# A change to a kernel

A Trainium2 kernel in raw Bass. Each change is traced through the code before it is run; then its result is given, and at the end why.

## The inputs

From the reference program:

~~~python
kernel_name = 'mk_macaron_d1_jaxref_r8_beb9ea'
_drawn_inputs = setup_inputs
def setup_inputs(seed: int=0):
    np.random.seed(seed)
    _w = jnp.asarray
    def _L0_attn_setup():
        import jax, jax.numpy as jnp
        import numpy as np
        D_MODEL = 128
        N_HEAD = 16
        HEAD_DIM = D_MODEL // N_HEAD
        EPS = 1e-06
        B, T = (4, 128)
        def _eml(x, agg, eps=EPS):
            return jnp.log(jnp.abs(x) + eps) - jnp.log(agg + eps)
        def _split_heads(t):
            b, s, _ = t.shape
            return t.reshape(b, s, N_HEAD, HEAD_DIM).transpose(0, 2, 1, 3)
        key = jax.random.key(seed)
        k0, k1, k2, k3 = jax.random.split(key, 4)
        x = jax.random.normal(k0, (B, T, D_MODEL), dtype=jnp.float32)
        bound = 0.1 / np.sqrt(D_MODEL)
        w_qkv = jax.random.uniform(k1, (3 * D_MODEL, D_MODEL), jnp.float32, -bound, bound)
        w_ky = jax.random.uniform(k2, (D_MODEL, D_MODEL), jnp.float32, -bound, bound)
        w_proj = jax.random.uniform(k3, (D_MODEL, D_MODEL), jnp.float32, -bound, bound)
        return {'x': x, 'w_qkv': w_qkv, 'w_ky': w_ky, 'w_proj': w_proj}
    _L0_attn_in = _L0_attn_setup()
    def _L0_ffn_setup():
        import jax, jax.numpy as jnp
        import numpy as np
        S, N, D, F, E = (256, 8, 128, 512, 8)
        STD = 0.02
        key = jax.random.key(seed)
        ks = jax.random.split(key, 5)
        x = jax.random.normal(ks[0], (S, N, D), dtype=jnp.float32)
        Wg = jax.random.normal(ks[1], (E, D), dtype=jnp.float32) * STD
        W1 = jax.random.normal(ks[2], (E, F, D), dtype=jnp.float32) * STD
        b1 = jnp.zeros((E, F), dtype=jnp.float32)
        W2 = jax.random.normal(ks[3], (E, D, F), dtype=jnp.float32) * STD
        b2 = jnp.zeros((E, D), dtype=jnp.float32)
        return {'x': x, 'Wg': Wg, 'W1': W1, 'b1': b1, 'W2': W2, 'b2': b2}
    _L0_ffn_in = _L0_ffn_setup()
    _d = {'L0_attn_x': _L0_attn_in['x'], 'L0_attn_w_qkv': _L0_attn_in['w_qkv'], 'L0_attn_w_ky': _L0_attn_in['w_ky'], 'L0_attn_w_proj': _L0_attn_in['w_proj'], 'L0_ffn_Wg': _L0_ffn_in['Wg'], 'L0_ffn_W1': _L0_ffn_in['W1'], 'L0_ffn_b1': _L0_ffn_in['b1'], 'L0_ffn_W2': _L0_ffn_in['W2'], 'L0_ffn_b2': _L0_ffn_in['b2']}
    _x0 = _d['L0_attn_x']
    _d['L0_attn_x'] = jax.random.normal(jax.random.fold_in(jax.random.key(seed), 1), (4, 512, 128), dtype=_x0.dtype)
    del _x0
    return _d
def setup_inputs(seed=0):
    import zlib
    import numpy as np
    out = dict(_drawn_inputs(seed))
    spreads = {'L0_ffn_b1': (0.0, 0.8), 'L0_ffn_b2': (0.0, 0.457)}
    factors = {'L0_attn_w_qkv': 8.0,
     'L0_attn_w_ky': 8.0,
     'L0_attn_w_proj': 8.0,
     'L0_ffn_Wg': 2.965,
     'L0_ffn_W1': 5.925,
     'L0_ffn_W2': 5.367}
    for name, (base, spread) in spreads.items():
        noise = np.random.default_rng([zlib.crc32(name.encode()), seed]).standard_normal(out[name].shape)
        drawn = base * np.exp(spread * noise) if base else spread * noise
        out[name] = jnp.asarray(drawn.astype(out[name].dtype))
    for name, factor in factors.items():
        out[name] = (out[name] * factor).astype(out[name].dtype)
    return out
~~~

## The kernel

This version passes the check below. Parts that the changes do not touch are left out, as marked.

~~~python
import numpy as np
import concourse.bass as bass
from concourse import mybir
from contextlib import ExitStack
P = 128
NT = 16
NB, TB = 4, 4
SEQ = TB * P
E, F = 8, 512
FC = F // P
W1_W = F + FC
RING = 4
FETCHED, FASTER = 4, 7
NS = NT + E - 1
H, HD = 16, 8
HP = H // 2
# ... lines 17 to 26 left out
MASKED = -3.0e4
STEPS = NB * HP
LAG = HP + 4
SEG_J = ((0,), (3, 1), (2,))
SEG_N = (512, 512, 256)
# ... lines 32 to 38 left out
SLOTS = (slice(0, 2), slice(2, 4), slice(4, 6))
TWO_SLOTS = LAG
AV_BANK = 6
QV_BANK = 6
WEIGH_TILES = (0, 1, 3, 2)
AO_COL = 256
J_OFF = {0: 0, 3: 512, 1: 640, 2: 1024}
HEAD_W = 1280
STACK_DMAS = 16 * PRODUCTS
A_AT = HP - 1
R_AT = A_AT + 1
Q_AT = R_AT + 1
C_AT = LAG + HP - 1
V_AT = C_AT + 1
N_AT = LAG + HP + 1
T_AT = N_AT + 1
P_AT = T_AT + 1
X_AT = P_AT + 1
END_STEP = (NB - 1) * HP + X_AT + 2
LN_PARTS = ((0, 0, 2), (0, 2, 4), (1, 0, 1), (1, 1, 4), (2, 0, 3), (2, 3, 4))
PROJECTIONS = ((0, 0), (1, 0), (2, 0), (0, 1), (1, 1), (2, 1), (0, 2), (0, 3), (1, 2), (1, 3), (2, 2), (2, 3))
STACKS = ((0, 1), (1, 2), (2, 3), (3, 4), (4, 5), (5, 6), (6, 8), (8, 10), (10, 12))
FIRST_PROJECTIONS = 3
FIRST_ROWS = 2
LN_EARLY = (NB - 1) * HP + N_AT
TURN_AT = ((NB - 1) * HP + Q_AT + 8, (NB - 1) * HP + Q_AT + 9, STEPS + LAG - 1, (NB - 1) * HP + X_AT)
MIDDLE = (1, 2)
ROUTE_TILES = ((0, 8), (8, 16)), ((0, 8), (8, 16))
SCORE_BANKS, RANK_BANKS, INDEX_BANK, COEF_BANK = ((2, 3), (3, 2)), ((4, 5), (5, 4)), 2, 3
DVE_ROWS = ((0, 5), (5, 10), (10, 14))
POOL_ROWS = ((14, 15), (15, 16))
TURN_BANK = ((0, 1, 0, 1), (0, 1, 0, 7), (7, 7, 0, 1))
def part_no(r, i):
    return r * len(ROUTE_TILES[0]) + i + 1
def leaving(v):
    return v - 3 if v % 2 == 1 and 0 <= v - 3 < STEPS else None
def fills_before(s):
    return 3 * min(s, STEPS) + 3 * max(0, min(s - LAG, STEPS))
def a_fill(s, g):
# ... lines 78 to 83 stand in the diff
    return b_fill(v, 2) if v < STEPS else fills_before(v + LAG)
HEADS_IN = {ao_fill(v): leaving(v) + 2 for v in range(STEPS + 3) if leaving(v) is not None}
def build(nc, x_in, wattn_in, wg_in, w1_in, w2_in, b2_in, out):
    f32, bf16, u32, i32 = mybir.dt.float32, mybir.dt.bfloat16, mybir.dt.uint32, mybir.dt.int32
    ALU, ACT, AX = mybir.AluOpType, mybir.ActivationFunctionType, mybir.AxisListType.X
    ds = bass.ds
    ctx = ExitStack()
    with ctx:
        def sb(name, shape, dt=f32):
            return ctx.enter_context(nc.sbuf_tensor(name, shape, dt))
        def sem(name):
            return ctx.enter_context(nc.semaphore(name))
        X = sb("X", [P, NT, P])
        R1 = sb("R1", [P, 8192])
        W1 = R1[:, 0:RING * W1_W].rearrange("p (r n) -> p r n", r=RING)
        W2 = R1[:, RING * W1_W:RING * W1_W + E * F]
        XN2 = R1[:, 0:2048].rearrange("p (n d) -> p n d", n=NT)
        XNT2 = R1[:, 2048:4096]
        REM = R1[:, 4096:5120].rearrange("p (r n) -> p r n", r=2)
        WB = R1[:, 0:5120].rearrange("p (r n) -> p r n", r=2)
        QP3 = R1[:, 5120:5888].bitcast(bf16).rearrange("p (t n) -> p t n", t=TERMS)
        AOT = R1[:, 5888:6400]
        AO = R1[:, 6400:6976].rearrange("p (i h c) -> p i h c", i=TB, h=H)
        NUM = R1[:, 6976:7488].rearrange("p (i h c) -> p i h c", i=TB, h=H)
        OT = R1[:, 7488:8000]
        QREM = OT
        stats = R1[:, 8000:8096].rearrange("p (n s) -> p n s", n=NT)
        mv = R1[:, 8096:8128].rearrange("p (n s) -> p n s", n=NT)
        lnt = R1[:, 8128:8192].rearrange("p (k n) -> p k n", k=4)
        R2 = sb("R2", [P, 4608])
        R2W = R2[:, :].rearrange("p (r n) -> p r n", r=3)[:, 0:3:2, 0:HEAD_W]
        VS = R2[:, HEAD_W:1536].rearrange("p (k h c) -> p k h c", k=2, h=H)
        R2B = R2[:, :].bitcast(bf16).rearrange("p (r t n) -> p r t n", r=3, t=TERMS)
        R3 = sb("R3", [P, 24576])
        stacks = R3[:, :].bitcast(bf16).rearrange("p (s q n) -> p s q n", s=3, q=HP)
        QS, YS, KS = stacks[:, 0], stacks[:, 1], stacks[:, 2]
# ... lines 120 to 179 left out
        agg = sb("agg", [P, TB, 2, STEPS])
# ... lines 181 to 186 left out
        PS = ctx.enter_context(nc.psum_tensor("PS", [P, 8, 512], f32))
# ... lines 188 to 220 left out
        s_ex = sem("exp_scores")
        s_oh = sem("onehot_ready")
        s_rk = sem("ranks_ready")
        s_pos = sem("positions_ready")
        s_xl = [sem(f"sorted_rows_{t}_loaded") for t in range(NT)]
        s_px = sem("sorted_rows_transposed")
        s_vx = sem("sorted_rows_t_copied")
        s_up = sem("up_done")
        s_h = sem("gelu_done")
        s_dn = sem("down_done")
        s_tc = sem("tile_onehot_coefficients_ready")
        s_cf = sem("slot_coefficients_summed")
        s_y = sem("y_copied")
        s_xd = sem("x_scattered_back")
        s_xg = [sem(f"x_{b}_reloaded") for b in range(NB)]
        s_xr = sem("residual_ready")
        s_pj = sem("projection_done")
        s_hi = sem("first_term_ready")
        s_rem = sem("remainder_ready")
        s_lo = sem("terms_ready")
        s_mid = sem("second_term_ready")
        s_stk = [sem(f"stack_{i}_written") for i in range(len(STACKS))]
        s_stk0 = [sem(f"stack_{i}_first_half_written") for i in range(2)]
        s_wh = sem("half_wise_weights_ready")
        s_qv = sem("qv_done")
        s_qc = sem("q_copied")
        s_vc = sem("v_copied")
        s_pa = sem("ly_ready")
        s_e = sem("exp_summed")
        s_qsc = sem("q_scaled")
        s_qt = sem("scaled_q_transposed")
        s_qhi = sem("scaled_q_first_term")
        s_qrem = sem("scaled_q_remainder")
        s_qmid = sem("scaled_q_second_term")
        s_qlo = sem("scaled_q_terms_ready")
# ... lines 256 to 261 stand in the diff
        s_aotp = sem("av_transposed")
        s_ao = sem("av_copied")
        s_cv = sem("v_prefix_done")
        s_vs1 = sem("sums_of_two_value_tiles_ready")
        s_vs = sem("sums_of_value_tiles_ready")
        s_pool = sem("pool_chain")
        s_apre = sem("agg_sums_ready")
        s_arec = sem("agg_reciprocals_ready")
        s_dpre = sem("last_denominator_part_ready")
        s_den = sem("denominators_summed")
        s_linv = sem("last_inverse_deviation_begun")
        s_drec = sem("denominator_reciprocal_ready")
        s_ck = sem("ck_ready")
        s_vp = sem("v_prefix_scaled")
        s_num = sem("attn_out_ready")
        s_sum = sem("last_attn_out_summed")
        s_ot = sem("attn_out_transposed")
        s_otc = sem("attn_out_t_copied")
        s_pr = sem("attn_projected")
        s_out = sem("output_stored")
        aggf = agg[:, :, :, :].rearrange("p i par s -> p (i par s)")
        WCOL = (0, 2, 3)
        def weights(v):
            return (WB[:, 0].rearrange("p (r n) -> p r n", r=2), WB[:, 1].rearrange("p (r n) -> p r n", r=2),
                    R2W)[v % 3]
        def stack_rows(t):
            return slice(t, P, PRODUCTS)
        def spread(a, axis, n):
            shape = list(a.shape)
            shape[axis] = n
            return a.broadcast_to(shape)
        def ckf(b):
            return ck[:, b % 2, :, :].rearrange("p i h -> p (i h)")
        block = ctx.enter_context(nc.Block())
        def rows_of(terms, term):
            return [t for t in range(len(terms)) if terms[t] == term]
        @block.sync
        def _(sp):
# ... lines 300 to 347 left out
            def scaled_q_stack(b):
                if b == 1:
                    sp.wait_ge(s_stk[6], STACK_DMAS)
                if b >= 2:
                    sp.wait_ge(s_pb, 6 * HP * (b - 1))
# ... lines 353 to 378 left out
            sp.wait_ge(s_pb, 6 * STEPS)
# ... lines 380 to 383 left out
            sp.wait_ge(s_aotp, STEPS // 2)
# ... lines 385 to 394 left out
        def _(pool):
# ... lines 396 to 398 left out
            pool.affine_select(out=ident[:, :], in_=ident[:, :], compare_op=ALU.not_equal, fill=1.0,
                               base=0, pattern=[[-1, P]], channel_multiplier=1).then_inc(s_c, 1)
            ok = dict(allow_small_or_imprecise_dtypes=True)
            pool.iota(em8[:, :], [[1, E]], base=-E, channel_multiplier=0, **ok).then_inc(s_c0, 1)
# ... lines 403 to 405 left out
            pool.affine_select(out=utri[:, :], in_=utri[:, :], compare_op=ALU.is_gt, fill=0.0,
                               base=0, pattern=[[1, P]], channel_multiplier=-1).then_inc(s_c, 1)
            pool.iota(j128[:, :], [[P, NT]], base=0, channel_multiplier=0, **ok).then_inc(s_c0, 1)
            pool.iota(rows[:, :], [[1, P]], base=0, channel_multiplier=0, **ok).then_inc(s_c0, 1)
            pool.iota(lower8[:, :, :], [[1, E], [-1, E]], base=0, channel_multiplier=0, **ok)\
                .then_inc(s_c0, 1)
            pool.iota(slot_no[:, :], [[1, NS]], base=0, channel_multiplier=0, **ok).then_inc(s_c0, 1)
            pool.iota(number[:, :], [[1, 1]], base=0, channel_multiplier=1, **ok).then_inc(s_c0, 1)
            pool.iota(bound[:, :, :], [[P, NS], [-P, E]], base=P - 1, channel_multiplier=0, **ok)\
                .then_inc(s_c0, 1)
            pool.wait_ge(s_c0, 11)
            pool.affine_select(out=bound[:, :, :], in_=bound[:, :, :], compare_op=ALU.is_ge, fill=4.0 * NT * P,
                               base=NT - 2, pattern=[[-1, NS], [1, E]], channel_multiplier=0).then_inc(s_c0, 1)
# ... lines 419 to 421 left out
            pool.iota(seen[:, :], [[P, TB]], base=1, channel_multiplier=1, **ok).then_inc(s_c0, 1)
# ... lines 423 to 426 left out
            pool.affine_select(out=tri[:, :], in_=tri[:, :], compare_op=ALU.is_ge, fill=0.0,
                               base=0, pattern=[[1, P]], channel_multiplier=-1).then_inc(s_c, 1)
            for at in (SEQ - P, SEQ):
                pool.affine_select(out=MA[:, at:at + P], in_=MA[:, at:at + P], compare_op=ALU.is_ge,
                                   fill=MASKED, base=0, pattern=[[-1, P]], channel_multiplier=1)\
                    .then_inc(s_c, 1)
            for at in (0, P):
                pool.affine_select(out=MB[:, at:at + P], in_=MB[:, at:at + P], compare_op=ALU.is_ge,
                                   fill=0, base=0, pattern=[[1, P]], channel_multiplier=-1)\
# ... lines 436 to 453 left out
            def slot_experts(r):
# ... lines 455 to 457 left out
                link(pool.tensor_scalar(mapm, mapm, 0.0, None, ALU.is_ge))
# ... lines 459 to 553 left out
                else:
                    pool.wait_ge(s_cv, b)
                of = [V[:, b * TB + i, :, 0:HD] for i in range(3)]
                pool.tensor_tensor(VS[:, 0], of[0], of[1], ALU.add).then_inc(s_vs1, 1)
                pool.wait_ge(s_vs1, b + 1)
                pool.tensor_tensor(VS[:, 1], VS[:, 0], of[2], ALU.add).then_inc(s_vs, 1)
            def key_counts(b):
                pool.wait_ge(s_ck, b + 1)
                if b:
                    pool.wait_ge(s_num, b)
                den = rt[:, 5, :]
                seen_h = spread(seen[:, :].rearrange("p (n o) -> p n o", o=1), 2, H)
                link(pool.tensor_tensor(den.rearrange("p (i h) -> p i h", i=TB), ck[:, b % 2, :, :],
                                        seen_h, ALU.mult))
                if b == NB - 1:
                    pool.tensor_scalar(den, den, EPS, None, ALU.add).then_inc(s_dpre, 1)
                else:
                    link(pool.tensor_scalar(den, den, EPS, None, ALU.add))
            def scaled_q_terms(b):
                pool.wait_ge(s_qrem, b + 1)
                if b:
                    pool.wait_ge(s_qps, STACK_DMAS * b)
                pool.tensor_copy(QP3[:, 1, :], QREM).then_inc(s_qmid, 1)
                pool.wait_ge(s_qmid, b + 1)
                pool.tensor_tensor(QP3[:, 2, :], QREM, QP3[:, 1, :], ALU.subtract).then_inc(s_qlo, 1)
            def normalise(b):
                aof = AO.rearrange("p i h c -> p (i h) c")
                numf = NUM.rearrange("p i h c -> p (i h) c")
                pool.wait_ge(s_vp, b + 1)
                pool.wait_ge(s_ao, HP * (b + 1))
                if b == NB - 1:
                    pool.tensor_tensor(numf, numf, aof[:, :, 0:HD], ALU.add).then_inc(s_sum, 1)
                    return
                den = rt[:, 5, :]
                pool.tensor_tensor(den, den, aof[:, :, HD], ALU.add).then_inc(s_den, 1)
                link(pool.tensor_tensor(numf, numf, aof[:, :, 0:HD], ALU.add))
# ... lines 590 to 596 stand in the diff
                        agg_sums(b)
                    if at == R_AT:
                        scale_q(b)
                    if at == Q_AT:
                        scaled_q_terms(b)
                    if at == C_AT - 5:
                        value_sums(b)
                    if at == V_AT:
                        key_counts(b)
                    if at == N_AT:
                        normalise(b)
                m = s - 1 + FIRST_PROJECTIONS
                if s == 1:
                    second_term(2)
                    third_term(2)
                if 0 < s < A_AT:
                    second_term(m)
                    third_term(m)
                elif s == A_AT:
                    second_term(m)
                elif s == R_AT:
                    third_term(m - 1)
                    second_term(m)
                elif s == Q_AT:
                    third_term(m - 1)
                    second_term(m)
                    third_term(m)
                for b in range(NB):
                    if s - b * HP == Q_AT:
                        query_part(b)
            last_inverse(1, (NB - 1) * TB)
            pool.wait_ge(s_pa, TB * STEPS)
            scaled_differences(1)
            slot_experts(1)
            row_onehots(1)
            gather(1)
            scatter_back(1)
        @block.scalar
        def _(act):
# ... lines 636 to 639 left out
            def deviations(part):
                _, b0, b1 = LN_PARTS[part]
                act.wait_ge(s_var, part + 1)
# ... lines 643 to 718 left out
                    act.dma_start(YS[stack_rows(t), 0:HP // 2, 0:SEQ], SP3[0][0:P // 2, term, SEQ:2 * SEQ])\
                        .then_inc(s_stk0[1], 16)
            deviations(2)
            copy_xnt(1, 0, 1, XNT2)
            first_term(0)
            deviations(3)
            first_term(1)
            for m in range(2):
                second_term(m)
            first_keys(0, s_hi)
            first_keys(1, s_mid)
            copy_xnt(1, 1, 3, XNT2)
            tables(EXP_AND_LN)
            def after(s):
                if s == 0:
                    for t in range(FIRST_ROWS):
                        q_rows(t)
                    first_term(2)
                if s == 2:
                    copy_xnt(1, 3, 4, XNT2)
                if s + FIRST_PROJECTIONS < len(PROJECTIONS):
                    first_term(s + FIRST_PROJECTIONS)
                if FIRST_ROWS <= s < NT // 2:
                    q_rows(s)
                for b in range(NB):
                    if s == b * HP + T_AT:
                        act.wait_ge(s_ot, b + 1)
                        act.wait_ge(s_qlo, min(b + 2, NB))
                        act.activation(OT, PS[:, 7, :], ACT.Copy).then_inc(s_otc, 1)
            def exponentials(s, g):
                act.wait_ge(s_read, a_fill(s, g) + 1)
                for i, at in Y_TILES[g]:
                    for par in range(2):
                        e = CL[g][:, par, at:at + (i + 1) * P]
                        act.activation(e, e, ACT.Exp, scale=SCALE,
# ... lines 754 to 762 stand in the diff
                act.activation(QP3[:, 0, :], PS[:, 7, :], ACT.Copy).then_inc(s_qhi, 1)
            def av_out(v):
                act.wait_ge(s_av, TB * (v // 2 + 1))
                if v == 0:
                    act.wait_ge(s_stk[7], STACK_DMAS)
                else:
                    act.wait_ge(s_aotp, v // 2)
                act.activation(AOT, PS[:, AV_BANK, :], ACT.Copy).then_inc(s_aot, 1)
            for s in range(END_STEP):
# ... lines 772 to 777 stand in the diff
                    av_out(leaving(v))
                if LAG <= s <= STEPS:
                    exponentials(s - 1, 2)
                if 0 <= v < STEPS:
                    logs(v, 0)
                for b in MIDDLE:
                    if s - b * HP == Q_AT + 1:
                        scaled_q(b)
                if s < STEPS:
                    exponentials(s, 0)
                    exponentials(s, 1)
                if s < LAG - 1:
                    exponentials(s, 2)
                after(s)
                for b in range(2):
                    if s == TURN_AT[b]:
                        copy_xnt(2, b, b + 1, XNT1)
                if s == TURN_AT[2] + 1:
                    copy_xnt(2, 2, 3, XNT1)
                if s == LN_EARLY:
                    deviations(4)
                if s == LN_EARLY + 1:
                    normal_rows(0, 6, 3)
            copy_xnt(2, 3, 4, XNT1)
            deviations(5)
            tables(EXP_AND_LN)
            normal_rows(6, 12, 3)
            normal_rows(12, 16, 4)
            ffn(1)
        @block.vector
        def _(dve):
            done = [0]
            def mark(ins, times=1):
                done[0] += times
                ins.then_inc(s_dve, 1)
            def settle():
# ... lines 814 to 823 left out
            def variance(part):
                _, b0, b1 = LN_PARTS[part]
# ... lines 826 to 828 left out
            def inverse(part):
                k, b0, b1 = LN_PARTS[part]
                var, std, inv, tmp = (lnt[:, j, b0 * TB:b1 * TB] for j in range(4))
                dve.wait_ge(s_std, part + 1)
# ... lines 833 to 840 left out
            def deviation(part):
                variance(part)
                inverse(part)
            def normal_rows(part, xn):
                _, b0, b1 = LN_PARTS[part]
# ... lines 846 to 848 left out
            def layer_norm(part, xn):
                deviation(part)
                normal_rows(part, xn)
# ... lines 852 to 861 left out
            def route_scores(r, i):
                n0, n1 = ROUTE_TILES[r][i]
                n, part = n1 - n0, part_no(r, i)
# ... lines 865 to 869 left out
                dve.wait_ge(s_sc, part)
                link(dve.reduce_max(mx_, scores, axis=AX))
                dve.tensor_tensor(sh_, scores, over_e(mx_), ALU.subtract).then_inc(s_sh, 1)
                dve.wait_ge(s_sh, part)
                dve.wait_ge(s_c, 3)
                link(dve.scalar_tensor_tensor(out=cand_, in0=sh_, scalar=0.0, in1=over_n(em8[:, :], n),
                                              op0=ALU.is_ge, op1=ALU.mult))
# ... lines 877 to 998 left out
                u, c = m // 2, m % 2
                dve.wait_ge(s_mid, m + 1)
                dve.tensor_tensor(SP3[u][:, 2, c * SEQ:(c + 1) * SEQ], REM[:, c, :],
                                  SP3[u][:, 1, c * SEQ:(c + 1) * SEQ], ALU.subtract).then_inc(s_lo, 1)
            reloaded(0)
            layer_norm(2, XN2)
            for b in range(1, NB):
                reloaded(b)
            variance(3)
            remainder(0)
            inverse(3)
            remainder(1)
            for m in range(2):
                last_term(m)
            normal_rows(3, XN2)
            def clip_scores(s, g):
                n = Y_N[g]
                dve.wait_ge(s_pa, 6 * s + 2 * (g + 1))
                if s:
                    dve.wait_ge(s_e, 8 * (s - 1) + Y_EXPS[g])
                mask = MA[:, Y_MASK[g]:Y_MASK[g] + n].rearrange("p (o n) -> p o n", o=1)
                dve.scalar_tensor_tensor(
                    out=CL[g][:, :, :], in0=PS[:, SLOTS[slot(a_fill(s, g))], 0:n], scalar=-CLIP,
                    in1=spread(mask, 1, 2), op0=ALU.max, op1=ALU.min).then_inc(s_read, 1)
            def abs_scores(v, g):
                n, at = SEG_N[g], 512 * g
                dve.wait_ge(s_pb, 6 * v + 2 * (g + 1))
                if v == 2 and g == 0:
                    for i in (2, 3, 4, 5, 8):
                        dve.wait_ge(s_stk[i], STACK_DMAS)
                elif v >= 3:
                    dve.wait_ge(s_av, TB * ((v - 3) // 2) + (1, 3, 4)[g])
                mask = MB[:, SEG_MASK[g]:SEG_MASK[g] + n].rearrange("p (o n) -> p o n", o=1)
                dve.tensor_tensor(
                    weights(v)[:, :, at:at + n].bitcast(i32),
                    PS[:, SLOTS[slot(b_fill(v, g))], 0:n].bitcast(i32),
                    spread(mask, 1, 2), ALU.bitwise_and).then_inc(s_read, 1)
            def heads_out(v):
                dve.wait_ge(s_aotp, v // 2 + 1)
                w = 2 * (HD + 1)
                bank = 2 * slot(ao_fill(v + 3))
                for par in range(2):
                    at = v % HP * (HD + 1) + par * HP * (HD + 1)
                    dve.tensor_copy(
                        AO.rearrange("p i h c -> p i (h c)")[:, :, at:at + w],
                        PS[:, bank, AO_COL:AO_COL + TB * 2 * w].rearrange("p (i r) -> p i r", i=TB)
                        [:, :, par * w:(par + 1) * w]).then_inc(s_ao, 1)
            def v_prefix(b):
                dve.wait_ge(s_cv, b + 1)
                dve.wait_ge(s_ck, b + 1)
                if b:
                    dve.wait_ge(s_ot, b)
                dve.tensor_tensor(NUM.rearrange("p i h c -> p (i h) c"),
                                  PS[:, 7, :].rearrange("p (h c) -> p h c", c=HD),
                                  over_e(ckf(b), HD), ALU.mult).then_inc(s_vp, 1)
            def scaled_q_terms(b):
                if b not in MIDDLE:
                    dve.wait_ge(s_qt, b + 1)
                    if b:
                        dve.wait_ge(s_qps, STACK_DMAS * b)
                    dve.tensor_copy(QP3[:, 0, :], PS[:, 7, :]).then_inc(s_qhi, 1)
                dve.wait_ge(s_qhi, b + 1)
                dve.tensor_tensor(QREM, PS[:, 7, :], QP3[:, 0, :], ALU.subtract).then_inc(s_qrem, 1)
            def after(s):
                for b in range(NB):
                    at = s - b * HP
                    if at == R_AT:
                        dve.wait_ge(s_apre, b + 1)
                        dve.reciprocal(rt[:, 0:2, :], rt[:, 0:2, :]).then_inc(s_arec, 1)
                    if at == Q_AT and b not in MIDDLE:
                        scaled_q_terms(b)
                m = s - 1 + FIRST_PROJECTIONS
                if s == 1:
                    remainder(2)
                    dve.wait_ge(s_c, 9)
                    for t in range(FIRST_ROWS):
                        v_rows(t)
                if s and m < len(PROJECTIONS):
# ... lines 1077 to 1079 left out
                for b in range(NB):
                    at = s - b * HP
                    if at == V_AT:
                        v_prefix(b)
                    if b == NB - 1 and at == N_AT:
                        dve.wait_ge(s_dpre, 1)
                        dve.wait_ge(s_ao, HP * NB)
                        den = rt[:, 5, :]
                        link(dve.tensor_tensor(den, den, AO.rearrange("p i h c -> p (i h) c")[:, :, HD],
                                               ALU.add))
                        dve.reciprocal(den, den).then_inc(s_drec, 1)
                        numf = NUM.rearrange("p i h c -> p (i h) c")
                        dve.wait_ge(s_sum, 1)
                        dve.wait_ge(s_drec, NB)
                        dve.tensor_tensor(numf, numf, over_e(den, HD), ALU.mult).then_inc(s_num, 1)
                    if b and at == X_AT:
                        residual(b)
                        moments(b)
            def residual(b):
                dve.wait_ge(s_pr, b + 1)
                xb = X[:, b * TB:(b + 1) * TB, :]
                dve.tensor_tensor(xb, PS[:, 7, :].rearrange("p (n d) -> p n d", n=TB), xb,
                                  ALU.add).then_inc(s_xr, 1)
                dve.wait_ge(s_xr, b + 1)
            def between(s, g):
                for b in range(NB):
                    at = s - b * HP
                    if g == 0 and at == N_AT + 1 and b < NB - 1:
                        dve.wait_ge(s_den, b + 1)
                        dve.reciprocal(rt[:, 5, :], rt[:, 5, :]).then_inc(s_drec, 1)
                    if b == 0 and at == X_AT + 1:
                        if g == 0:
                            residual(b)
                        if g == 1:
                            moments(b)
                    if b in MIDDLE and g == 1 and at == Q_AT + 1:
                        scaled_q_terms(b)
            for s in range(END_STEP):
                v = s - LAG
# ... lines 1119 to 1125 stand in the diff
                    if s < STEPS:
                        clip_scores(s, g)
                    between(s, g)
                after(s)
                if s == LN_EARLY - 1:
                    variance(4)
                if s == LN_EARLY:
                    inverse(4)
                    route_scores(1, 0)
            variance(5)
            route_ranks(1, 0)
            dve.wait_ge(s_std, 6)
            dve.reciprocal(lnt[:, 2, (NB - 1) * TB:], lnt[:, 1, (NB - 1) * TB:]).then_inc(s_linv, 1)
            route_scores(1, 1)
            route_ranks(1, 1)
            ffn(1)
        @block.tensor
        def _(pe):
            def turn(k, g):
                if k == 0:
                    pe.wait_ge(s_x[g], 16)
                if k == 2:
                    pe.wait_ge(s_xr, g + 1)
                if g >= 2 and k < 2:
                    pe.wait_ge(s_xnt, NB * k + g - 1)
                for j in range(TB):
                    n = g * TB + j
                    if k == 1:
                        pe.wait_ge(s_xn, NT + n + 1)
                    last = pe.transpose(PS[:, TURN_BANK[k][g], j * P:(j + 1) * P],
                                        (XN2 if k == 1 else X)[:, n, :], ident[:, :])
                last.then_inc(s_tp, 1)
            def gate(r, i, n0, n1):
                for n in range(n0, n1):
                    if n % TB == 0:
                        pe.wait_ge(s_xnt, 2 * NB * r + n // TB + 1)
# ... lines 1162 to 1231 left out
            def ffn(r):
# ... lines 1233 to 1238 left out
                for s in range(NS + 1):
                    before = e
# ... lines 1241 to 1248 left out
                    else:
                        down(r, s - 1, before)
# ... lines 1251 to 1264 left out
            def project(m):
                which, b = PROJECTIONS[m]
                if m >= 2:
                    pe.wait_ge(s_hi, m - 1)
                    pe.wait_ge(s_rem, m - 1)
                if b == NB - 1:
                    pe.wait_ge(s_xnt, 2 * NB)
                pe.matmul(PS[:, PJ_BANK + m % 2, :], WH[:, m, :] if m < 2 else WA[:, WCOL[which], :],
                          XNT2[:, b * SEQ:(b + 1) * SEQ], start=True, stop=True).then_inc(s_pj, 1)
            def q_v_rows(t):
                if t >= 2:
                    pe.wait_ge(s_qc, t - 1)
                    pe.wait_ge(s_vc, 2 * (t - 1))
                if t == 3:
                    pe.wait_ge(s_xnt, 2 * NB)
                for k in range(2):
                    n = 2 * t + k
                    last = pe.matmul(PS[:, QV_BANK + t % 2, k * 2 * P:(k + 1) * 2 * P],
                                     XNT2[:, n * P:(n + 1) * P], WA[:, 0:2, :], start=True, stop=True)
                last.then_inc(s_qv, 1)
            pe.wait_ge(s_wa, 16)
            idle_products(44, INDEX_BANK)
            turn(1, 0)
            pe.wait_ge(s_xnt, NB + 1)
            pe.wait_ge(s_wh, 2)
            for m in range(2):
                project(m)
            for t in range(FIRST_ROWS):
                q_v_rows(t)
            project(2)
            for b in range(1, NB - 1):
                turn(1, b)
            pe.wait_ge(s_xnt, 2 * NB - 1)
            pe.wait_ge(s_c, 9)
            def slot_free(n):
                if n == 3 * TWO_SLOTS:
# ... lines 1301 to 1307 stand in the diff
                b, hp, n = s // HP, s % HP, a_fill(s, g)
                slot_free(n)
                for i, at in Y_TILES[g]:
                    for par in range(2):
                        rows = slice(64 * par, 64 * par + KROWS)
                        last = pe.matmul(PS[:, SLOTS[slot(n)], :][:, par, at:at + (i + 1) * P],
                                         QS[rows, hp, (b * TB + i) * P:(b * TB + i + 1) * P],
                                         YS[rows, hp, b * SEQ:b * SEQ + (i + 1) * P], start=True, stop=True)
                        if (i, at) == Y_TILES[g][-1]:
                            last.then_inc(s_pa, 1)
            def scores_b(v, g):
                b, hp, n = v // HP, v % HP, b_fill(v, g)
                slot_free(n)
                at = 0
                for j in SEG_J[g]:
                    w = SEQ - j * P
                    for par in range(2):
                        rows = slice(64 * par, 64 * par + KROWS)
                        last = pe.matmul(PS[:, SLOTS[slot(n)], :][:, par, at:at + w],
                                         KS[rows, hp, (b * TB + j) * P:(b * TB + j + 1) * P],
                                         QPS[rows, (b + 1) % 2, hp, j * P:SEQ], start=True, stop=True)
                        if j == SEG_J[g][-1]:
                            last.then_inc(s_pb, 1)
                    at += w
# ... lines 1332 to 1337 stand in the diff
                for u in (v, v + 1):
                    for par in range(2):
                        quad = QUAD * (2 * par + u % 2)
                        head = ((b * TB + j) * H + par * HP + u % HP) * (HD + 1)
                        last = pe.matmul(PS[quad:quad + QUAD, AV_BANK, j * P:SEQ],
                                         VF[:, head:head + QUAD],
                                         weights(u)[:, par, J_OFF[j]:J_OFF[j] + SEQ - j * P],
                                         start=piece == 0, stop=piece == TB - 1)
                last.then_inc(s_av, 1)
            def weighed_t(v):
                pe.wait_ge(s_aot, v // 2 + 1)
                slot_free(ao_fill(v + 3))
                used = ident[:, :].rearrange("p (q r) -> p q r", r=QUAD)[:, :, 0:HD + 1]
                for i in range(TB):
                    at = AO_COL + i * 4 * (HD + 1)
                    last = pe.matmul(PS[:, 2 * slot(ao_fill(v + 3)), at:at + 4 * (HD + 1)],
                                     AOT[:, i * P:(i + 1) * P], used, start=True, stop=True)
                last.then_inc(s_aotp, 1)
            def v_prefix(b, part):
                if part == 0:
                    if b + 1 < NB:
                        pe.wait_ge(s_qrem, b + 2)
                    if b:
                        pe.wait_ge(s_xr, b)
                    if b == NB - 1:
                        pe.wait_ge(s_xnt, 2 * NB + 2)
                    pe.matmul(PS[:, 7, :], tri[:, :], V[:, b * TB:(b + 1) * TB, :, 0:HD], start=True, stop=False)
                else:
                    pe.wait_ge(s_vs, b + 1)
                    pe.matmul(PS[:, 7, P:2 * P], ones[:, :], V[:, b * TB:b * TB + 1, :, 0:HD], start=False, stop=False)
                    pe.matmul(PS[:, 7, 2 * P:SEQ], ones[:, :], VS, start=False, stop=True).then_inc(s_cv, 1)
            def after(s):
                if s != 1 and s + FIRST_PROJECTIONS < len(PROJECTIONS):
                    project(s + FIRST_PROJECTIONS)
                if s == 2:
                    pe.wait_ge(s_qc, 2)
# ... lines 1374 to 1402 left out
            for s in range(END_STEP):
                v = s - LAG
# ... lines 1405 to 1414 left out
                if 0 <= v < STEPS and v % HP == 0:
                    pe.wait_ge(s_qps, STACK_DMAS * (v // HP + 1))
                for g in range(3):
                    if g == 2 and s == LN_EARLY:
                        idle_products(3, RANK_BANKS[1][0])
                    if g == 2 and leaving(v) is not None:
                        weighed_t(leaving(v))
                    if 0 <= v < STEPS:
                        scores_b(v, g)
                    if g == 0 and leaving(v) is not None:
                        weigh(leaving(v), 2)
                        if s >= STEPS:
                            weigh(leaving(v), 3)
                    if g == 0 and s >= STEPS and leaving(v + 1) is not None:
                        weigh(leaving(v + 1), 0)
                    if s == 2 and g == 2:
                        project(1 + FIRST_PROJECTIONS)
                    if s < STEPS:
                        scores_a(s, g)
                    if s < STEPS and g == 0 and leaving(v) is not None:
                        weigh(leaving(v), 3)
                    if s < STEPS and g == 0 and leaving(v + 1) is not None:
                        weigh(leaving(v + 1), 0)
                    if g == (1 if s < STEPS else 2) and leaving(v + 1) is not None:
                        weigh(leaving(v + 1), 1)
                    if s % HP == C_AT % HP and 0 <= s - C_AT < STEPS:
                        for k in ((0,), (1,), ())[g]:
                            v_prefix((s - C_AT) // HP, k)
                after(s)
                if s == TURN_AT[0]:
                    pe.wait_ge(s_xr, NB - 1)
                    turn(2, 0)
                if s == TURN_AT[1]:
                    pe.wait_ge(s_xnt, 2 * NB + 1)
                    turn(2, 1)
                if s == TURN_AT[2]:
# ... lines 1451 to 1457 stand in the diff
                    idle_products(6)
                if s == LN_EARLY + 1:
                    idle_products(3)
                if s == LN_EARLY + 2:
                    ranks(1, 0)
                    gate(1, 1, 8, 12)
            pe.wait_ge(s_ao, STEPS)
            pe.wait_ge(s_aot, STEPS // 2)
            turn(2, 3)
            idle_products(3)
            gate(1, 1, 12, 16)
            idle_products(5)
            ranks(1, 1)
            ffn(1)
def kernel(L0_attn_x, L0_attn_w_qkv, L0_attn_w_ky, L0_attn_w_proj, L0_ffn_Wg, L0_ffn_W1, L0_ffn_b1,
           L0_ffn_W2, L0_ffn_b2):
    import concourse.bacc as bacc
    from concourse.bass_utils import run_bass_kernel_spmd
    def c(a):
        return np.ascontiguousarray(a)
    wq, wk, wv = np.split(np.asarray(L0_attn_w_qkv), 3, axis=0)
    def by_channel(w):
        return np.transpose(np.asarray(w).reshape(HP, 2, HD, P), (1, 2, 0, 3)).reshape(P, P).T
    def by_head(w):
        return np.transpose(np.asarray(w).reshape(HP, 2, HD, P), (1, 0, 2, 3)).reshape(P, P).T
    proj = np.transpose(np.asarray(L0_attn_w_proj).reshape(P, HP, 2, HD), (2, 1, 3, 0)).reshape(P, P)
    wattn = np.stack([by_channel(wq), by_head(wv), by_channel(L0_attn_w_ky), by_channel(wk), proj], 1)
    arrays = {
        "x": c(np.asarray(L0_attn_x).reshape(NT * P, P)),
        "wattn": c(wattn),
        "wg": c(np.asarray(L0_ffn_Wg).T),
        "w1": c(np.concatenate([np.transpose(np.asarray(L0_ffn_W1), (0, 2, 1)),
                                np.transpose(np.asarray(L0_ffn_b1).reshape(E, FC, P), (0, 2, 1))], 2)),
        "w2": c(np.transpose(np.asarray(L0_ffn_W2).reshape(E, P, FC, P), (3, 0, 2, 1)).reshape(P, E * F)),
        "b2": c(L0_ffn_b2),
    }
# ... lines 1494 to 1500 left out
~~~

## The check

Each version is built for the chip and then run in the instruction-level simulator with its race detector on. The run must end, and the outputs must be finite and agree with the reference within bounds. A version can fail by a data race, a semaphore race, a deadlock, NaN or inf, wrong values, a read of memory that it has not written, or a refusal by the build. The simulator fills memory that was never written with NaN and refuses most reads of bytes that still belong to an earlier tile.

## Change 1, to the kernel above

~~~diff
--- before.py
+++ after.py
@@ -78,6 +78,11 @@
     return fills_before(s) + (2 * g + 1 if s >= LAG else g)
 def b_fill(v, g):
     return fills_before(v + LAG) + (2 * g if v + LAG < STEPS else g)
+ABS_FROM = STEPS - LAG
+FULL_FILLS = fills_before(STEPS)
+def dve_reads(n):
+    k = n - FULL_FILLS
+    return n + 1 if k < 0 else FULL_FILLS + 2 * (k // 3) + min(k % 3, 1) + 1
 def slot(n):
     return n % 2 if n < 3 * TWO_SLOTS else (n + 2) % 3
 def ao_fill(v):
@@ -256,6 +261,8 @@
         s_qps = sem("scaled_q_stacked")
         s_pb = sem("l_ready")
         s_read = sem("score_slots_read")
+        s_abs = sem("magnitudes_of_act_ready")
+        s_low = sem("magnitudes_masked")
         s_ln = sem("ln_done")
         s_av = sem("av_done")
         s_aot = sem("av_out_of_psum")
@@ -590,7 +597,14 @@
                 pool.wait_ge(s_drec, b + 1)
                 pool.tensor_tensor(numf, numf, spread(den.rearrange("p (n o) -> p n o", o=1), 2, HD),
                                    ALU.mult).then_inc(s_num, 1)
+            def lower_triangle(v):
+                pool.wait_ge(s_ln, 2 * v + 2)
+                diagonal = weights(v)[:, :, J_OFF[2]:J_OFF[2] + P]
+                pool.affine_select(out=diagonal, in_=diagonal, compare_op=ALU.is_ge, fill=0.0, base=0,
+                                   pattern=[[0, 2], [1, P]], channel_multiplier=-1).then_inc(s_low, 1)
             for s in range(END_STEP):
+                if ABS_FROM < s - LAG <= STEPS:
+                    lower_triangle(s - LAG - 1)
                 for b in range(NB):
                     at = s - b * HP
                     if at == A_AT:
@@ -754,9 +768,18 @@
                                        accum_out=aggf[:, ds(s + (2 * i + par) * STEPS, 1)])\
                             .then_inc(s_e, 1)
             def logs(v, part):
-                act.wait_ge(s_read, b_fill(v, (0, 2)[part]) + 1)
+                if v >= ABS_FROM and part == 1:
+                    act.wait_ge(s_read, dve_reads(b_fill(v, 1)))
+                    act.wait_ge(s_abs, v - ABS_FROM + 1)
+                else:
+                    act.wait_ge(s_read, dve_reads(b_fill(v, (0, 2)[part])))
                 w = weights(v)[:, :, (0, SEQ)[part]:(SEQ, HEAD_W)[part]]
                 act.activation(w, w, ACT.Ln, bias=1.0, scale=1.0).then_inc(s_ln, 1)
+            def magnitudes(v):
+                act.wait_ge(s_pb, 6 * v + 6)
+                act.wait_ge(s_av, TB * ((v - 3) // 2) + 4)
+                act.activation(weights(v)[:, :, 1024:HEAD_W], PS[:, SLOTS[slot(b_fill(v, 2))], 0:SEG_N[2]],
+                               ACT.Abs).then_inc(s_abs, 1)
             def scaled_q(b):
                 act.wait_ge(s_qt, b + 1)
                 act.wait_ge(s_qps, STACK_DMAS * b)
@@ -772,6 +795,8 @@
                 v = s - LAG
                 if s > STEPS and leaving(v) is not None:
                     av_out(leaving(v))
+                if ABS_FROM < v <= STEPS:
+                    magnitudes(v - 1)
                 if 1 <= v <= STEPS:
                     logs(v - 1, 1)
                 if s <= STEPS and leaving(v) is not None:
@@ -1119,7 +1144,7 @@
                 if v == 1:
                     dve.wait_ge(s_lo, 12)
                 for g in range(3):
-                    if 0 <= v < STEPS:
+                    if 0 <= v < STEPS and (g < 2 or v < ABS_FROM):
                         abs_scores(v, g)
                     if g == 2 and leaving(v) is not None:
                         heads_out(leaving(v))
@@ -1301,7 +1326,11 @@
                     pe.wait_ge(s_hi, 12)
                     pe.wait_ge(s_rem, 12)
                 elif n >= 2:
-                    pe.wait_ge(s_read, n - (1 if n < 3 * TWO_SLOTS else 2))
+                    before = n - (2 if n < 3 * TWO_SLOTS else 3)
+                    if before >= FULL_FILLS and (before - FULL_FILLS) % 3 == 2:
+                        pe.wait_ge(s_abs, (before - FULL_FILLS) // 3 + 1)
+                    else:
+                        pe.wait_ge(s_read, dve_reads(before))
                     if n - 3 in HEADS_IN:
                         pe.wait_ge(s_ao, HEADS_IN[n - 3])
             def scores_a(s, g):
@@ -1332,6 +1361,8 @@
             def weigh(v, piece):
                 j = WEIGH_TILES[piece]
                 pe.wait_ge(s_ln, 2 * v + (3 if piece == 0 else 4))
+                if j == 2 and v >= ABS_FROM:
+                    pe.wait_ge(s_low, v - ABS_FROM + 2)
                 if piece == 0 and v:
                     pe.wait_ge(s_aot, v // 2)
                 b = v // HP
@@ -1451,7 +1482,8 @@
                     slot_free(fills_before(END_STEP) + 1)
                     turn(2, 2)
                 if s == LN_EARLY - 1:
-                    pe.wait_ge(s_read, fills_before(END_STEP))
+                    pe.wait_ge(s_read, dve_reads(fills_before(END_STEP) - 2))
+                    pe.wait_ge(s_abs, LAG)
                     gate(1, 0, 0, 2)
                 if s == LN_EARLY:
                     gate(1, 0, 2, 8)
~~~

### Trace

1. The diff, hunk by hunk.
 - Helpers: `ABS_FROM = 32 - 12 = 20`, `FULL_FILLS = fills_before(32) = 96 + 60 = 156`, and `dve_reads`, which maps a fill number to a `s_read` count.
 - New semaphores `s_abs` and `s_low`.
 - Pool: `lower_triangle(v)` for v = 20..31 masks `weights(v)[:, :, 1024:1152]` in SBUF.
 - ACT: `logs` has new waits. `magnitudes(v)` reads columns 0:256 of both PSUM banks of the slot of `b_fill(v, 2)` and writes `weights(v)[:, :, 1024:1280]`.
 - DVE: `abs_scores(v, 2)` is dropped for v >= 20. `heads_out` stays.
 - PE: `slot_free`, `weigh` and the wait before `gate(1, 0, 0, 2)` are changed.

2. Counts of `s_read`. For v >= 20, `b_fill(v, g) = 156 + 3(v - 20) + g`, and DVE now reads g = 0 and 1 only.
 - `dve_reads(156) = 157`, `dve_reads(157) = 158`, `dve_reads(159) = 159`.
 - Last trip, v = 31: fill 190 has k = 34, giving 156 + 22 + 1 + 1 = 180. Total reads are 156 + 24 = 180.
 - The wait `dve_reads(fills_before(END_STEP) - 2)` uses fill 190, so 180 is reachable. `s_abs` reaches 12 = `LAG`.
 - Below 156 the function gives n + 1, the old count. The counts agree.

3. `slot_free`. For n >= 36, `before = n - 3`, which lies in the same slot because `slot(n) = (n + 2) % 3`.
 - n = 158 (v = 20): before = 155, so `s_read` >= 156.
 - n = 161 (v = 21): before = 158, k = 2, so `s_abs` >= 1, set by `magnitudes(20)`.
 - n = 193 (for `turn(2, 2)`): before = 190, k % 3 = 1, so `s_read` >= 180.
 - For n < 36, `before = n - 2` gives n - 1 as before. A slot is refilled only after its score reader is done.

4. Is `magnitudes` ordered and legal? It waits `s_pb` >= 6v + 6, all six increments of step v, and `s_av` >= 4((v - 3)//2) + 4, all four pieces of the pair that used the same weight buffer. For v = 21 that is 40, reached at PE v = 21, and ACT runs it at v = 22. Shapes are [P, 2, 256] on both sides. ACT may read PSUM and write SBUF, and the Trainium skill's ScalarE page puts abs in every table set. `logs(v, 1)` then waits on `s_abs`, so its in-place read follows the write. This closes.

5. Is the mask still right without the AND with MB? Segment 2 is tile j = 2 at `J_OFF[2] = 1024`: the diagonal block, then a full block. `Ln(1 + |x|)` is finite on the unmasked part. `affine_select` keeps column - partition >= 0 and fills 0, the triangle that MB had. It waits `s_ln` >= 2v + 2, which is `logs(v, 1)`. PE's piece 3 (j = 2) waits `s_low` >= v - 20 + 2, which covers both members of the pair. For the last pair (30) that is 12, and Pool makes 12. The next writer of the masked columns waits for the completed `s_av`, which follows that PE wait. Values hold.

6. Could the new Pool waits close a cycle? At s = 35, v = 23, `weigh(20, 3)` needs `lower_triangle(21)`, run by Pool at s = 34 after `logs(21, 1)` of ACT step 34. At s = 37 `normalise(2)` needs `s_ao` = 24, hence `weigh(22, 3)` with `s_low` >= 4, given by `lower_triangle(23)` at Pool step 36. At s = 44 `lower_triangle(31)` precedes `key_counts(3)`. ACT `av_out` at step s needs PE's g = 0 pieces of that step, which do not need `magnitudes(v - 1)`. No cycle appears.

7. What went with the removed `abs_scores(v, 2)`? It held `dve.wait_ge(s_pb, 6 * v + 2 * (g + 1))`, that is 6v + 6, and it stood just before `heads_out(leaving(v))` in the g = 2 pass. `heads_out` itself waits only `s_aotp`.
 - `heads_out` reads `PS[:, bank, AO_COL:...]` with `bank = 2 * slot(ao_fill(v + 3))`. For step v, that argument is v itself, so the fill is `b_fill(v, 2)`.
 - At v = 21: fill 161, slot 163 % 3 = 1, bank 2, columns 256 to 399.
 - PE in the g = 2 pass of that step runs `weighed_t(18)`, which writes bank 2, columns 256 to 399, and increments `s_aotp` to 10. Next it runs `scores_b(21, 2)`, which writes banks 2 and 3, columns 0 to 255.

8. Does anything order `heads_out(18)` with `scores_b(21, 2)`? On DVE the preceding wait is now that of `abs_scores(21, 1)`, `s_pb` >= 130, whose increments come from the g = 1 pass, before `weighed_t`. `heads_out(18)` then waits `s_aotp` >= 10, met as `weighed_t` ends.
 On PE, `scores_b(21, 2)` calls `slot_free(161)`, already satisfied for `weighed_t`; `n - 3 = 158` belongs to v = 20, for which `leaving` is None, so it adds no `s_ao` wait. PE can therefore write bank 2 while DVE reads bank 2, over the same partitions.
 The bytes are disjoint, but the Trainium skill's PSUM page says TensorE writes and VectorE reads on one bank and quadrant collide even at disjoint columns, and that semaphores must guard by bank. In the old code `s_pb` >= 6v + 6 made `scores_b(v, 2)` finish before the DVE read; PE's next use of the bank waited on `HEADS_IN`.

9. How often, and what else shares the bank? It recurs at v = 21, 23, ..., 31; v = 33 has no scores. `magnitudes(21)` on ACT also reads bank 2 after `s_pb` alone, with no wait on `s_ao`, so an ACT read and the DVE read are unordered too. That overlap is less likely, since ACT gets there a step later.

10. Counts, values, mask and progress hold. The first fault is at v = 21: `heads_out(18)` against `scores_b(21, 2)` in PSUM bank 2, with PE's writes directly following the increment that releases DVE. The only doubt is whether the detector goes by bank or by bytes; the check names bank conflicts only as the chip does. The forecast is a PSUM bank conflict between PE and DVE.

Verdict before the run: it fails with a data race (chance of passing: 22 in 100).

### Result

The version failed with a data race.

~~~text
PsumBankConflict: PSUM bank conflict (core 0): DVE READ(PS) and the earlier PE WRITE(PS) both use PSUM bank 2, partitions 0-31, and nothing orders them: the earlier instruction is PE instruction #1073 and engine DVE is only synchronized with PE instructions through #1072.
Prior Instruction I-7188 :  PE Matmult wait:S[magnitudes_of_act_ready]>=1 out=[dt.float32@PS_set+1024:[[4096, 128], [1, 256]]] in=[dt.bfloat16@QPS_set+6912:[[8192, 64], [1, 256]], dt.bfloat16@R3_set+44288:[[49152, 64], [1, 128]]] start_tensor_calc=True stop_tensor_calc=True tile_size=(64, 128) tile_position=(0, 0)  update:S[l_ready]++1
Current Instruction I-3770 : DVE TensorCopy wait:S[av_transposed]>=10 out=[dt.float32@R1_set+6418:[[8192, 128], [144, 4], [1, 18]]] in=[dt.float32@PS_set+1280:[[4096, 128], [36, 4], [1, 18]]]  update:S[av_copied]++1
~~~

## Trying a fix

Steps 7 and 8 found it: DVE's copy, released by `av_transposed` >= 10 (#1072), reads bank 2 from offset 1280 while `scores_b(21, 2)`, #1073, writes from 1024. Restore the lost `s_pb` bound; step 9's unordered ACT read also needs `s_ao`.

~~~diff
--- before.py
+++ after.py
@@ -779,4 +779,6 @@
                 act.wait_ge(s_pb, 6 * v + 6)
                 act.wait_ge(s_av, TB * ((v - 3) // 2) + 4)
+                if leaving(v) is not None:
+                    act.wait_ge(s_ao, leaving(v) + 2)
                 act.activation(weights(v)[:, :, 1024:HEAD_W], PS[:, SLOTS[slot(b_fill(v, 2))], 0:SEG_N[2]],
                                ACT.Abs).then_inc(s_abs, 1)
@@ -1061,4 +1063,6 @@
             def heads_out(v):
                 dve.wait_ge(s_aotp, v // 2 + 1)
+                if ABS_FROM <= v + 3 < STEPS:
+                    dve.wait_ge(s_pb, 6 * (v + 3) + 6)
                 w = 2 * (HD + 1)
                 bank = 2 * slot(ao_fill(v + 3))
~~~

At v = 21 the copy now waits for `s_pb` >= 132, after both `scores_b(21, 2)` products, and `magnitudes(21)` waits for `s_ao` = 20, after `heads_out(18)`. The bound skips `heads_out(30)`, whose step has no scores. No cycle appears: ACT waits one step later for a DVE copy whose PE and ACT inputs belong to earlier work. What remains is a later fault hidden by the first, perhaps in left-out lines; a pass is expected. Chance of passing: 85 in 100.

The patched version passed the check.

The pass shows that counts and progress hold with both new waits. It does not show the `magnitudes` wait needed, because no run tested that hunk alone, and the patched version was not run on a chip. The patch cures the fault, giving up the overlap of `heads_out` with `scores_b` and with `magnitudes` in one bank. Change 1 stays whole. The printed lines show no further place to mend.

## Why change 1 failed

The Trainium skill's PSUM page gives the deciding rule: guard by bank and quadrant, not by address. The same rule covers an ACT read against a DVE read. Before the change, the wait inside `abs_scores(v, 2)` also protected `heads_out`.

By that page, overlapping accesses there raise `PSUM_COLLISION` and mostly spoil the read even at disjoint columns, so a run on a chip would go wrong whenever the two overlap (not run).

The trace in hindsight. Steps 7 and 8 decided it: they traced the lost `s_pb` wait to the pair in the message.

Step 9 is false in "after `s_pb` alone": `magnitudes(21)` also waits `s_av` >= 40. That wait does not order it against `heads_out(18)`, so the second pair named there stands by the code, though no run of the failing version shows it; the patched version orders it. Step 4's "This closes" is therefore too wide: its waits order `magnitudes` after the scores and after the weight buffer's last use, but not against `heads_out`, the other reader of the bank.

Step 3's "For n >= 36" should be n > 36: `slot_free(36)` takes the `n == 3 * TWO_SLOTS` branch and has no `before`, and fill 33 lies in another slot; nothing rests on it. Step 10's clause that the check names bank conflicts is also false, since the check's list has "a data race" and no bank conflict. The result settles the doubt in step 10: the checker goes by bank, not bytes.

The patched version also supports steps 2 to 6 on counts, mask and progress, since its edits only add waits.

To carry over. When a PSUM read moves from one engine to another, list the waits that leave with the removed read, and check every later access by the old engine that leaned on them; in PSUM, that means any access to the same bank and quadrant, even at disjoint columns. Then check the new reader against those accesses too.
